# A change to a kernel

A Trainium2 kernel in raw Bass. Each change is traced through the code before it is run; then its result is given, and at the end why.

## The inputs

From the reference program:

~~~python
kernel_name = 'mk_gps_d2_gnn_r8_21a7ee'
~~~

The reference program's inputs, by name, type and shape:

~~~text
x: float32 [1250, 512]
src: int32 [20000]
dst: int32 [20000]
edge_attr_8: float32 [20000, 8]
L0_gnn_ln_g: float32 [512]
L0_gnn_ln_b: float32 [512]
L0_gnn_Wq: float32 [512, 512]
L0_gnn_bq: float32 [512]
L0_gnn_Wk: float32 [512, 512]
L0_gnn_bk: float32 [512]
L0_gnn_Wv: float32 [512, 512]
L0_gnn_bv: float32 [512]
L0_gnn_W1: float32 [512, 512]
L0_gnn_b1: float32 [512]
L0_gnn_W2: float32 [512, 512]
L0_gnn_b2: float32 [512]
L0_mix_Wqkv: float32 [1536, 512]
L0_mix_Wout: float32 [512, 512]
L0_mix_bout: float32 [512]
L0_ffn_Wg: float32 [512, 8]
L0_ffn_bg: float32 [8]
L0_ffn_W1: float32 [8, 512, 256]
L0_ffn_b1: float32 [8, 256]
L0_ffn_W2: float32 [8, 256, 512]
L0_ffn_b2: float32 [8, 512]
L1_gnn_W1l: float32 [512, 512]
L1_gnn_b1l: float32 [512]
L1_gnn_W1r: float32 [512, 512]
L1_gnn_W2l: float32 [512, 512]
L1_gnn_b2l: float32 [512]
L1_gnn_W2r: float32 [512, 512]
L1_gnn_ln1_w: float32 [512]
L1_gnn_ln1_b: float32 [512]
L1_gnn_ln2_w: float32 [512]
L1_gnn_ln2_b: float32 [512]
L1_mix_Wq: float32 [512, 512]
L1_mix_Wk: float32 [512, 512]
L1_mix_Wv: float32 [512, 512]
L1_mix_Wo: float32 [512, 512]
L1_mix_bo: float32 [512]
L1_mix_proj: float32 [266, 64]
L1_ffn_Wg: float32 [512, 16]
L1_ffn_bg: float32 [16]
L1_ffn_We: float32 [16, 512, 512]
L1_ffn_be: float32 [16, 512]
~~~

## The kernel

This version passes the check below. Parts that the changes do not touch are left out, as marked.

~~~python
from collections import namedtuple
from contextlib import ExitStack
import concourse.bass as bass
from concourse import mybir
import numpy as np
P = 128
N = 1250
D = 512
E = 20000
H = 8
HD = D // H
NT = 10
NP = NT * P
LAST = N - (NT - 1) * P
KC = D // P
# ... lines 16 to 23 left out
HI, LO = 80, 16
# ... lines 25 to 45 left out
def constants():
# ... lines 47 to 54 left out
    first = h % (P // LO) == 0
    c[:HI, 352:432] = (g[:, None] == g[None, :]) & (h[:, None] < h[None, :])
    c[:HI, 432:512] = g[:, None] == g[None, :]
    c[:HI, 512:592] = first[:, None] & (g[:, None] < g[None, :])
    c[:HI, 592:603] = first[:, None] & (g[:, None] < np.arange(11)[None, :])
# ... lines 60 to 66 left out
class Build:
# ... lines 68 to 71 left out
    def over(self, name, new, shape, dt=F32, words=0):
        return self.nc.alloc_sbuf_tensor_at(f"s{self.stage}_{new}", shape, dt, offset=self.where[name] + 4 * words)
    def tools(self, ctx, sems):
# ... lines 75 to 82 left out
        s = namedtuple("Semaphores", sems)(*[self.semaphore(f"{n}_{self.stage}") for n in sems.split()])
# ... lines 84 to 88 left out
    def semaphore(self, name):
        self.held.append(self.nc.alloc_semaphore(name))
        return self.held[-1]
# ... lines 92 to 104 left out
    def take(self):
        n, k = self.n, len(self.banks)
        self.n += 1
        if n >= k:
            self.pe.wait_ge(self.free, n - k + 1)
        return self.banks[n % k]
    def done(self, ins):
        ins.then_inc(self.full, 1)
# ... lines 113 to 115 left out
    def take(self):
        self.n += 1
        self.eng.wait_ge(self.full, self.n)
        return self.banks[(self.n - 1) % len(self.banks)]
    def done(self, ins):
        ins.then_inc(self.free, 1)
    def all_done(self):
        self.eng.wait_ge(self.free, self.n)
def product(nc, dst, lhs, rhs, first=True, last=True):
    for i, (x, y) in enumerate(zip(lhs, rhs)):
        ins = nc.tensor.matmul(dst, x, y, start=first and i == 0, stop=last and i == len(lhs) - 1)
    return ins
def product3(nc, dst, lh, ll, rh, rl):
    return product(nc, dst, lh + ll + lh, rh + rh + rl)
def tile(x, t):
    return [x[:, c, t * P:(t + 1) * P] for c in range(x.shape[1])]
def chunks(w, c0=0, cw=D):
    return [w[:, c, c0:c0 + cw] for c in range(w.shape[1])]
def transposes(nc, fill, rows, ident, t0, nt, c):
    dst = fill.take()
    for t in range(nt):
        last = nc.tensor.transpose(dst[:, t * P:(t + 1) * P], rows[:, t0 + t, c * P:(c + 1) * P], ident)
    fill.done(last)
# ... lines 139 to 186 left out
def bcast(v, parts=P):
    return v.rearrange("(a n) -> a n", a=1).broadcast_to([parts, v.shape[0]])
def prepare(b, top):
# ... lines 190 to 199 left out
    b.xnT = psb("xnT", [P, KC, NP])
# ... lines 201 to 216 left out
    with ExitStack() as ctx:
# ... lines 218 to 220 left out
        w_in = [b.semaphore(f"w_in{i}") for i in range(2)]
        kv_out = [b.semaphore(f"kv_out{i}") for i in range(4)]
# ... lines 223 to 242 left out
        before = sb("before", [EP, EP], BF16)
# ... lines 244 to 313 left out
        def _(act):
            n = [0]
            def take():
                n[0] += 1
                act.wait_ge(s.tp, n[0])
                return bank[(n[0] - 1) % 4]
# ... lines 320 to 338 left out
            for t0, nt in GRP:
                for c in range(KC):
# ... lines 341 to 343 left out
                    nc.scalar.activation(b.xnT[:, c, cols], src[:, 0:nt * P], ACT.Copy).then_inc(s.tp_free, 1)
        @block.vector
        def _(dve):
# ... lines 347 to 390 left out
            link(v.scalar_tensor_tensor(out=cum, in0=cum, scalar=off[:, 2:3], in1=hist, op0=ALU.add, op1=ALU.subtract))
# ... lines 392 to 394 left out
            v.tensor_tensor(base[1], by_tile, base[0], ALU.subtract).then_inc(s.based, 1)
# ... lines 396 to 458 left out
        def _(pe):
            n, m = [0], [0]
            def take():
                n[0] += 1
                if n[0] > 4:
                    pe.wait_ge(s.tp_free, n[0] - 4)
                return bank[(n[0] - 1) % 4]
            def fill():
# ... lines 467 to 495 left out
            def places(g):
                for t0, k in GROUPS[g]:
                    dst = fill()
# ... lines 499 to 511 left out
            for g in range(2, len(GROUPS)):
# ... lines 513 to 516 left out
                for i, t in fills_after(g):
                    if t < 0:
                        pe.wait_ge(w_in[i], 32)
                    dst = fill()
# ... lines 521 to 524 left out
def linear_attention(b, top):
    nc, a, cst = b.nc, b.a, b.cst
    ident = cst[:, 0:128]
    with ExitStack() as ctx:
        sb, ps, s = b.tools(ctx, "fa fa_free fd fd_free kmax kexp qsub qexp qn v_in krow qT_in ctx_in cv ca "
                                "dst_oh dst_ps dst_sb deg_out deg_in degmax q_in xh xl wh wl")
        w_in = [b.semaphore(f"mw_in{i}") for i in range(2)]
        sb("w_reg", [P, 2 * KC * D])
        w = [b.over("w_reg", f"w{i}", [P, KC, D], F32, i * KC * D) for i in range(2)]
        wl = [b.over("w_reg", f"wl{i}", [P, KC, D], F32R, i * KC * D) for i in range(2)]
# ... lines 535 to 548 left out
        xh, xl = b.over("qT", "xh", [P, KC, NP], F32R), b.over("xnT", "xl", [P, KC, NP], F32R)
# ... lines 550 to 568 left out
        def _(sp):
# ... lines 570 to 579 left out
            sp.wait_ge(s.fd, NT)
            sp.wait_ge(s.fa, 6 * KC + NT)
            sp.dma_start(b.q_rows[:, :, :], b.q_dram.rearrange("(t p) d -> p t d", p=P)).then_inc(s.q_in, 16)
            sp.wait_ge(s.fa, 9 * KC + NT)
# ... lines 584 to 595 left out
        def _(pe):
            na, nd = [0], [0]
            def fill_a():
                n = na[0]
                na[0] += 1
                if n >= 4:
                    pe.wait_ge(s.fa_free, n - 3)
# ... lines 603 to 611 left out
            def rows(dst, wi, t, sem):
                pe.wait_ge(s.wl, wi + 1)
                product3(nc, dst[:, :], tile(xh, t), tile(xl, t), chunks(wh[wi]), chunks(wl[wi])).then_inc(sem, 1)
            pe.wait_ge(b.wk_in, 16)
            for n, (c0, cw) in enumerate(CH):
                for m in range(KC):
                    dst = fill_a()
                    for c in range(KC):
                        last = nc.tensor.matmul(dst[:, 0:cw], wk[:, c, m * P:(m + 1) * P], b.xnT[:, c, c0:c0 + cw],
                                                start=(c == 0), stop=(c == KC - 1))
                    last.then_inc(s.fa, 1)
# ... lines 623 to 628 left out
            for t in range(NT):
                pe.wait_ge(s.xl, min(t // 4, 2) + 1)
                rows(fill_d(), 0, t, s.fd)
                rows(fill_a(), 1, t, s.fa)
            for m in range(KC):
                pe.wait_ge(s.kexp, m + 1)
                for t0, nt in GRP:
# ... lines 636 to 638 left out
                    last.then_inc(s.fa, 1)
            for t0, nt in GRP:
                pe.wait_ge(s.qn, t0 + nt)
                for m in range(KC):
# ... lines 643 to 645 left out
                    last.then_inc(s.fa, 1)
            pe.wait_ge(s.v_in, NT)
            pe.wait_ge(s.krow, 3 * KC)
            for m in range(KC):
# ... lines 650 to 653 left out
                last.then_inc(s.fd, 1)
            pe.wait_ge(s.qT_in, 3 * KC)
            for m in range(KC):
                pe.wait_ge(s.ctx_in, m + 1)
                for c0, cw in CH:
                    dst = fill_a()
                    nc.tensor.matmul(dst[:, 0:cw], cx[:, m, :], qT[:, m, c0:c0 + cw], start=True, stop=True).then_inc(s.fa, 1)
# ... lines 661 to 663 left out
        def _(act):
            n = [0]
            def empty(out, shape, sem):
                act.wait_ge(s.fa, n[0] + 1)
# ... lines 668 to 671 left out
                nc.scalar.activation(out, src, ACT.Copy).then_inc(s.fa_free, 1)
            link = chain(act, s.ca)
            for c0, cw in CH:
                nc.scalar.activation(xh[:, :, c0:c0 + cw], b.xnT[:, :, c0:c0 + cw], ACT.Copy).then_inc(s.xh, 1)
# ... lines 676 to 691 left out
            act.wait_ge(s.fa_free, n[0])
# ... lines 693 to 696 left out
            act.wait_ge(s.fa_free, n[0])
# ... lines 698 to 701 left out
            act.wait_ge(s.fa_free, n[0])
            act.sem_inc(s.qT_in, 3 * KC)
            for m in range(KC):
                for c0, cw in CH:
                    empty(b.xnT[:, m, c0:c0 + cw], cw, None)
            act.wait_ge(s.fa_free, n[0])
        @block.vector
        def _(dve):
# ... lines 710 to 725 left out
            def x_low(n):
                c0, cw = CH[n]
                dve.wait_ge(s.xh, n + 1)
                dve.wait_ge(s.fa, KC * (n + 1))
                nc.vector.tensor_tensor(xl[:, :, c0:c0 + cw], b.xnT[:, :, c0:c0 + cw], xh[:, :, c0:c0 + cw],
                                        ALU.subtract).then_inc(s.xl, 1)
            x_low(0)
            dve.wait_ge(s.dst_ps, 1)
            nc.vector.tensor_copy(deg_hl[:, :], bank[7][:3 * HB, 0:3 * LB]).then_inc(s.dst_sb, 1)
            for i in range(2):
                dve.wait_ge(s.wh, i + 1)
                nc.vector.tensor_tensor(wl[i][:, :, :], w[i][:, :, :], wh[i][:, :, :], ALU.subtract).then_inc(s.wl, 1)
            x_low(1)
            x_low(2)
            for m in range(KC):
                dve.wait_ge(s.fa_free, 2 * KC + m + 1)
# ... lines 742 to 750 left out
            for t in range(NT):
                dve.wait_ge(s.fd, t + 1)
                link(nc.vector.tensor_reduce(hm[:, t, 0, :], heads(bank[4 + t % 4][:, :]), AX.X, ALU.max))
                nc.vector.tensor_tensor(heads(q[:, t, :]), heads(bank[4 + t % 4][:, :]), each(hm[:, t, 0, :]),
                                        ALU.subtract).then_inc(s.qsub, 1)
# ... lines 756 to 762 left out
            for m in range(KC):
                dve.wait_ge(s.fd, NT + m + 1)
# ... lines 765 to 783 left out
def edge_scores(b, top):
# ... lines 785 to 792 left out
    b.last_stored = b.semaphore("last_stored")
# ... lines 794 to 802 left out
    b.w12_in = b.semaphore("w12_in")
    b.w1T, b.w2 = b.over("AT", "w1T", [P, KC, D], F32, KC * NP), b.over("AT", "w2", [P, KC, D], F32, KC * (NP - D))
    with ExitStack() as ctx:
        QUADS = -(-TILES // 4)
        sb, ps, s = b.tools(ctx, "identb ids idsT dist away ohT qe prod red wv_in vs vs_free v_sb")
        arrived = [b.semaphore(f"k_in{i}") for i in range(KB)]
# ... lines 809 to 814 left out
        v_out = [b.semaphore(f"v_out{i}") for i in range(2)]
# ... lines 816 to 937 left out
def edge_softmax(b, top):
# ... lines 939 to 944 left out
    b.v_arrived = [b.semaphore(f"v_in{i}") for i in range(VB)]
    with ExitStack() as ctx:
# ... lines 947 to 952 left out
        T = sb("T", [P, G, P])
# ... lines 954 to 975 left out
        def _(dve):
# ... lines 977 to 1023 left out
            def subtract(n):
                g0, g1 = third(n)
                dve.wait_ge(s.fin, n + 1)
                v.tensor_tensor(by_group(g0, g1), Wg[:, g0:g1, :, :].rearrange("p g h t -> p t (g h)"),
                                bank[3 + n][:, 0:(g1 - g0) * P].rearrange("p (x t) -> p t x", t=16), ALU.subtract).then_inc(s.less, 1)
            carry(0)
            carry(1)
            subtract(0)
            carry(2)
            subtract(1)
            subtract(2)
# ... lines 1035 to 1040 left out
        def _(pe):
# ... lines 1042 to 1054 left out
            def fold(m):
                dst = fw.take()
                lhs = chunks(b.w1T, m * P, P) if m < KC else [b1[:, c, :] for c in range(KC)]
                fw.done(product(nc, dst[:, :], lhs, chunks(b.w2)))
# ... lines 1059 to 1113 left out
def edge_sums(b, top):
    nc = b.nc
    with ExitStack() as ctx:
# ... lines 1117 to 1120 left out
        sb("parts", [P, 3 * KC * D])
        b.where_parts = b.where["parts"]
        part_of = lambda i, n, dt: b.over("parts", n, [P, KC, D], dt, i * KC * D)
# ... lines 1124 to 1158 left out
        def _(dve):
            link = chain(dve, s.cv)
            nc.vector.memset(zeros[:, :], 0.0).then_inc(s.zeroed, 1)
            def split(k, step):
# ... lines 1163 to 1167 left out
                elif step == 1:
                    ins = nc.vector.tensor_tensor(rest[:, :, :], w, w3[:, :, 0:H], ALU.subtract)
                elif step == 2:
                    ins = nc.vector.tensor_copy(w3[:, :, H:2 * H], rest[:, :, :])
                else:
                    ins = nc.vector.tensor_tensor(w3[:, :, 2 * H:3 * H], rest[:, :, :], w3[:, :, H:2 * H], ALU.subtract)
# ... lines 1174 to 1176 left out
            def low_part(n):
# ... lines 1178 to 1180 left out
                whole, high, low = ((b.w12, w12h, w12l), (wo, woh, wol))[i]
                nc.vector.tensor_tensor(low[:, c, :], whole[:, c, :], high[:, c, :], ALU.subtract)
# ... lines 1183 to 1268 left out
def attention_out(b, top):
# ... lines 1270 to 1278 left out
    b.wall_in = b.semaphore("wall_in")
    with ExitStack() as ctx:
        sb, ps, s = b.tools(ctx, "fa fa_free fd fd_free fv fv_half fv_free lg lg_free pf pf_free b_in listed routed g_in normed biased stats sd scaled xf cv cp "
# ... lines 1282 to 1288 left out
        b.wl = b.over("w12", "wl", [P, KC, D])
        wr_in = b.over("wr_in", "wr_rest", [P, 3, D])
        b.wr = [b.over("b12", "wr_first", [P, D])[:, :]] + [wr_in[:, i, :] for i in range(3)]
        bias, bout = b.over("wr_in", "bias", [P, 1, D]), b.over("b1", "bout", [P, D])
        mixh, mixl = b.over("wr_in", "mixh", [P, KC, P], F32R, D), b.over("xnT", "mixl", [P, KC, NP], F32R)
# ... lines 1294 to 1319 left out
        x_in = [b.semaphore(f"x_in{i}") for i in range(XB)]
        y_out = [b.semaphore(f"y_out{i}") for i in range(YB)]
        over = lambda name, shape, words: b.over("xnT", name, shape, F32, words)
# ... lines 1323 to 1331 left out
        vals, R0, mixT = b.vals, b.R0, b.xnT
# ... lines 1333 to 1336 left out
        def _(sp):
# ... lines 1338 to 1347 left out
            for t in range(NT):
                if t == NT - 1:
                    sp.wait_ge(s.fd, NT)
                    for e in range(EARLY, EXP0):
                        expert_in(sp, b, e)
                sp.wait_ge(s.xf, t + 1)
                sp.dma_start(b.x_rows[t * P:(t + 1) * P, :], vals[:, t, :]).then_inc(s.kept if t < 6 else s.stored, 16)
            for k in range(BLOCKS):
                sp.wait_ge(z.ysb, k + 1)
                sp.dma_start(y_slots[k * P:(k + 1) * P, :], y[k % YB][:, :]).then_inc(y_out[k % YB], 16)
                if k == 2:
                    sp.wait_ge(s.routed, 1)
                    sp.dma_start(b.wl[:, :, :], row_chunks(a["L1_gnn_W1lT"])).then_inc(z.wl_in, 16)
                    for c in range(KC):
                        sp.dma_start(b.wr[c], a["L1_gnn_W1rT"][c * P:(c + 1) * P, :]).then_inc(z.wl_in, 16)
# ... lines 1363 to 1366 left out
        def _(pool):
            link = chain(pool, s.cp)
            def mixed(t):
# ... lines 1370 to 1374 left out
                nc.gpsimd.tensor_tensor(mixl[:, :, t * P:(t + 1) * P], x, mixh[:, :, :], ALU.subtract).then_inc(s.mixl, 1)
# ... lines 1376 to 1395 left out
        def _(dve):
# ... lines 1397 to 1405 left out
            full = Emptier(dve, bank[3:5], s.fd, s.fd_free)
            turned_v = Emptier(dve, bank[0:2], s.fv_half, s.fv_free)
            def low(t):
                src = turned_v.take()
                if t >= 2:
                    dve.wait_ge(s.fd, t - 1)
                turned_v.done(v.tensor_tensor(vTl[t % 2][:, :, :], src[:, :].rearrange("p (c n) -> p c n", c=KC), vTh[t % 2][:, :, :],
                                              ALU.subtract))
            low(0)
            low(1)
# ... lines 1416 to 1465 left out
            for t in range(NT):
                if t + 2 < NT:
                    weigh(nc, b, t + 2).then_inc(s.normed, 1)
                if t:
                    norm.scales(dve, link, t - 1)
                    if t + 1 < NT:
                        low(t + 1)
# ... lines 1473 to 1491 left out
            nblk, upto, first = (per_e[:, k, :] for k in range(3))
# ... lines 1493 to 1496 left out
            link(v.tensor_tensor(first, upto, nblk, ALU.subtract))
            link(v.tensor_tensor(pick[:, :, :], two[:, :, :, :].rearrange("p t k e -> p (t k) e"), first.unsqueeze(1).broadcast_to([P, 2 * NT, EXP0]),
# ... lines 1499 to 1519 left out
            link(v.tensor_tensor(b.best[:, :, :], top8[:, :, 0:2], top8[:, :, 0:1].broadcast_to([P, NT, 2]), ALU.subtract))
            v.tensor_tensor(lgs[:, :, :], lgs[:, :, :], top8[:, :, 0:1].broadcast_to([P, NT, EXP0]), ALU.subtract).then_inc(s.shifted, 1)
# ... lines 1522 to 1552 left out
        def _(act):
            turned_v = Emptier(act, bank[0:2], s.fv, s.fv_half)
            full = Emptier(act, bank[2:3], s.fa, s.fa_free)
            def high(t):
                src = turned_v.take()
                if t >= 2:
                    act.wait_ge(s.fd, t - 1)
                turned_v.done(nc.scalar.activation(vTh[t % 2][:, :, :], src[:, :].rearrange("p (c n) -> p c n", c=KC), ACT.Copy))
            high(0)
            high(1)
            for t in range(NT + 1):
                if t:
                    norm.apply(act, vals[:, t - 1, :], R0[:, t - 1, :], t - 1).then_inc(s.xf, 1)
                    src = full.take()
                    full.done(nc.scalar.activation(mixT[:, :, (t - 1) * P:t * P], src[:, :].rearrange("p (c n) -> p c n", c=KC), ACT.Copy))
                if t + 2 < NT:
                    high(t + 2)
# ... lines 1570 to 1600 left out
        def _(pe):
            fv = Filler(pe, bank[0:2], s.fv, s.fv_free)
            fa = Filler(pe, bank[2:3], s.fa, s.fa_free)
            fd = Filler(pe, bank[3:5], s.fd, s.fd_free)
            def turn(fill, t):
                dst = fill.take()
                for c in range(KC):
                    last = nc.tensor.transpose(dst[:, c * P:(c + 1) * P], vals[:, t, c * P:(c + 1) * P], ident)
                fill.done(last)
            def logits(t):
                pe.wait_ge(s.fa_free, t + 1)
                if t >= 2:
                    pe.wait_ge(s.lg_free, t - 1)
                product(nc, lgb[t % 2][:, 0:EXP0], tile(mixT, t), chunks(wg, 0, EXP0)).then_inc(s.lg, 1)
# ... lines 1615 to 1624 left out
            for t in range(NT + 2):
# ... lines 1626 to 1631 left out
                if t < NT:
                    dst = fd.take()
                    pe.wait_ge(s.mixl, t + 1)
                    xh, xl = chunks(mixh, 0, P), tile(mixl, t)
                    product(nc, dst[:, :], xh + xl + xh, chunks(woh) * 2 + chunks(wol), last=False).then_inc(s.wo_used, 1)
                    pe.wait_ge(s.fv_free, t + 1)
                    xh, xl = chunks(vTh[t % 2], 0, P), chunks(vTl[t % 2], 0, P)
                    fd.done(product(nc, dst[:, :], xh + xl + xh, chunks(w12h) * 2 + chunks(w12l), first=False))
# ... lines 1640 to 1642 left out
                if 1 <= t <= NT:
                    pe.wait_ge(s.xf, t)
                    turn(fa, t - 1)
# ... lines 1646 to 1686 left out
                    pe.wait_ge(z.ysb, k - 1)
                for m in range(2):
                    last = nc.tensor.matmul(secb[k % 2][:, :], hT[k % 2][:, m, :],
                                            b.wall[:, bass.ds(of[k], 1), 2 * D + m * D:2 * D + (m + 1) * D].rearrange("p e n -> p (e n)"),
                                            start=(m == 0), stop=(m == 1))
                last.then_inc(z.sec, 1)
            turn_x(0)
            turn_x(1)
            pe.wait_ge(b.wall_in, 16 * (2 * EXP0 + 1))
            hidden(0)
            for k in range(BLOCKS):
                turn_h(k)
                if k + 1 < BLOCKS:
                    hidden(k + 1)
                if k + 2 < BLOCKS:
                    turn_x(k + 2)
                second(k)
            for r in regs:
                pe.free_register(r)
    b.route.close()
    b.fold.close()
def sage(b, top):
    nc, a, cst = b.nc, b.a, b.cst
    ident = cst[:, 0:128]
    with ExitStack() as ctx:
        sb, ps, s = b.tools(ctx, "fa fa_free fy fy_half fy_free fd fd_free stats sd scaled xn z_in hn hw hb h1 cv  "
                                "mid at_in w_in b_in lnv_in x3a wv_in wk_in whi wll wrl xf xlo x_out xh xl wvh wvl wkh wkl fv fv_free b2_in c24 cbt cbs b_hi b_st bb bbs acc")
        sb("w_reg", [P, 5 * D])
        wl, wr = b.wl, b.wr
        vec = sb("vec", [P, 3, D])
        h = sb("h", [P, NT, D])
        y_hi, y_lo = sb("y_hi", [P, NT, D], F32R), sb("y_lo", [P, NT, D], F32R)
        xhi = [sb(f"xhi{i}", [P, KC, P], F32R) for i in range(2)]
        xlo = [b.over("xnT", f"xlo{i}", [P, KC, P], F32R, (8 + i) * D) for i in range(2)]
        wlh, wrh = (b.over("xnT", n, [P, KC, D], F32R, k * KC * D) for k, n in enumerate(("wlh", "wrh")))
        wll = b.over("w_reg", "wll", [P, KC, D], F32R)
        wr_low = b.over("wr_in", "wr_low", [P, 3, D], F32R)
        wrl = [b.over("w_reg", "wrl_first", [P, D], F32R, KC * D)[:, :]] + [wr_low[:, i, :] for i in range(3)]
        xT_in = [b.semaphore(f"xT_in{i}") for i in range(len(CH))]
        xT_dram = nc.dram_tensor("xT_dram", (P, KC, NP), F32).ap()
        rdeg = sb("rdeg", [P, NT])
        norm = RowNorm(nc, sb, "n", s.stats, s.sd, s.scaled)
        bank = [ps(f"bank{i}", [P, D]) for i in range(8)]
        R0, xn, xnT, AT = b.R0, b.vals, b.xnT, b.AT
        GB = 4
        g_in = [b.semaphore(f"g_in{i}") for i in range(GB)]
        yg = [h[:, 6 + i, :] for i in range(GB)]
        E3 = 3 * EXP0
        b2 = b.over("y_lo", "b2", [E3, D], F32, 6 * D)
        combT = b.over("y_lo", "combT", [E3, NP], F32R, 7 * D)
        comb3 = b.over("y_lo", "comb3", [P, NT, E3], F32R, 7 * D + NP)
        b2_hi, b2_parts = b.over("y_hi", "b2_hi", [E3, D], F32R, 8 * D), b.over("y_hi", "b2_parts", [E3, D], F32R, 9 * D)
        third = sb("third", [E3, 1])
        T = [P, KC, NP]
        xh, xl = b.xh, b.xl = b.over("h", "xh", T, F32R), b.over("xnT", "xl", T, F32R)
# ... lines 1742 to 1747 stand in the diff
        LEFT = NT * (H * VW - D)
        wkl = b.wkl = b.over("y_lo", "wkl", [P, KC, D], F32R, LEFT)
        b.where_xh, b.where_v32 = b.where["h"], b.where["y_hi"]
        b.where_wkl, b.where_wkh = b.where["y_lo"] + 4 * LEFT, b.where["y_lo"] + 4 * (LEFT + H * M)
        wkh = b.wkh = b.over("y_lo", "wkh", [P, KC, D], F32R, LEFT + H * M)
        A32 = b.over("AT", "A32", [P, NT, NP])
        VEC = (("L1_gnn_b1l", "L1_gnn_ln1_w", "L1_gnn_ln1_b"), ("L1_gnn_b2l", "L1_gnn_ln2_w", "L1_gnn_ln2_b"))
        block = ctx.enter_context(nc.Block())
        @block.sync
        def _(sp):
            for i in range(3):
                sp.dma_start(b2[i * EXP0:(i + 1) * EXP0, :], a["L0_ffn_b2"]).then_inc(s.b2_in, 16)
            few = sp.value_load(b.few[0:1, 0:1], min_val=0, max_val=1)
            with sp.If(few == 0):
# ... lines 1762 to 1770 stand in the diff
                        sp.dma_start(wr[c], a["L1_gnn_W2rT"][c * P:(c + 1) * P, :]).then_inc(s.w_in, 16)
                else:
                    sp.wait_ge(s.acc, 4)
# ... lines 1774 to 1785 stand in the diff
            sp.dma_start(wk[:, :, :], row_chunks(a["L1_mix_Wk"])).then_inc(s.wk_in, 16)
        @block.tensor
        def _(pe):
            fa = Filler(pe, bank[:2], s.fa, s.fa_free)
            fy = Filler(pe, bank[2:4], s.fy, s.fy_free)
            fd = Filler(pe, bank[4:6], s.fd, s.fd_free)
            few = pe.value_load(b.few[0:1, 0:1], min_val=0, max_val=1)
            for n, (t0, nt) in enumerate(GRP):
                pe.wait_ge(s.c24, 3)
                if n == 2:
                    pe.wait_ge(s.cbs, 1)
                for t in range(nt):
                    last = nc.tensor.transpose(bank[6 + n % 2][:E3, t * P:(t + 1) * P], comb3[:, t0 + t, :].bitcast(F32), ident)
                last.then_inc(s.cbt, 1)
            pe.wait_ge(s.cbs, 3)
            pe.wait_ge(s.b_st, 1)
            def expert_bias(t):
                if t >= 2:
                    pe.wait_ge(s.bbs, t - 1)
                nc.tensor.matmul(bank[6 + t % 2][:, :], combT[:, t * P:(t + 1) * P], b2_parts[:, :], start=True, stop=True).then_inc(s.bb, 1)
            expert_bias(0)
            expert_bias(1)
            def turn(layer, t):
                pe.wait_ge((s.xn, s.h1)[layer], t + 1)
                dst = fa.take()
                for c in range(KC):
                    last = nc.tensor.transpose(dst[:, c * P:(c + 1) * P], (xn, h)[layer][:, t, c * P:(c + 1) * P], ident)
# ... lines 1813 to 1827 stand in the diff
                for yes, A, dt in ((1, AT, F32R), (0, A32, F32)):
                    fd.n, fa.n = n, m
                    with pe.If(few == yes):
                        if not yes:
                            pe.wait_ge(s.at_in, 16)
                        for t in range(NT):
                            dst = fd.take()
                            fd.done(product(nc, dst[:, :], [A[:, k, t * P:(t + 1) * P] for k in range(NT) for _ in range(2)],
                                            [y[:, k, :].bitcast(dt) for k in range(NT) for y in (y_hi, y_lo)]))
# ... lines 1837 to 1855 stand in the diff
            for t in range(NT):
                pe.wait_ge(s.xl, min(t // 4, len(CH) - 1) + 1)
                dst = fv.take()
                fv.done(product3(nc, dst[:, :], tile(xh, t), tile(xl, t), chunks(wvh), chunks(wvl)))
        @block.scalar
        def _(act):
            fa = Emptier(act, bank[:2], s.fa, s.fa_free)
# ... lines 1863 to 1873 stand in the diff
            def w_high(c):
                nc.scalar.activation(wlh[:, c, :] if c < KC else wrh[:, c - KC, :], wl[:, c, :] if c < KC else wr[c - KC], ACT.Copy
                                     ).then_inc(s.whi, 1)
# ... lines 1877 to 1887 stand in the diff
                    norm.apply(act, xn[:, t, :], R0[:, t, :], t).then_inc(s.xn, 1)
                    rows_in(t)
                if t >= 2:
                    y_high(t - 2)
            for layer, rows in ((0, h), (1, xn)):
                if layer:
                    for t in range(NT):
                        y_high(t)
# ... lines 1896 to 1902 stand in the diff
                    if t:
# ... lines 1904 to 1910 stand in the diff
                        h_in((t - 6) // 2)
                    if layer and t in (2, 3):
                        act.wait_ge(s.wv_in, 16)
                        for c in range(2 * t - 4, 2 * t - 2):
                            nc.scalar.activation(wvh[:, c, :], wv[:, c, :], ACT.Copy).then_inc(s.wvh, 1)
                    if layer and 4 <= t < 4 + len(CH):
                        act.wait_ge(xT_in[t - 4], 16)
                        c0, cw = CH[t - 4]
                        nc.scalar.activation(xh[:, :, c0:c0 + cw], xnT[:, :, c0:c0 + cw], ACT.Copy).then_inc(s.xh, 1)
            fv = Emptier(act, bank[6:8], s.fv, s.fv_free)
            for t in range(NT):
                src = fv.take()
                fv.done(nc.scalar.activation(v32[:, t, :, 0:HD], src[:, :].rearrange("p (h d) -> p h d", h=H), ACT.Copy))
                if t == 1:
                    act.wait_ge(s.wk_in, 16)
                if t in (1, 2):
                    for c in range(2 * t - 2, 2 * t):
                        nc.scalar.activation(wkh[:, c, :], wk[:, c, :], ACT.Copy).then_inc(s.wkh, 1)
        @block.vector
        def _(dve):
            v = nc.vector
            link = chain(dve, s.cv)
            fy = Emptier(dve, bank[2:4], s.fy_half, s.fy_free)
            fd = Emptier(dve, bank[4:6], s.fd, s.fd_free)
            v.tensor_copy(comb3[:, :, 0:EXP0], b.comb[:, :, :]).then_inc(s.c24, 1)
            dve.wait_ge(s.c24, 1)
            v.tensor_tensor(comb3[:, :, EXP0:2 * EXP0], b.comb[:, :, :], comb3[:, :, 0:EXP0], ALU.subtract).then_inc(s.c24, 1)
            v.tensor_copy(comb3[:, :, 2 * EXP0:E3], comb3[:, :, 0:EXP0]).then_inc(s.c24, 1)
# ... lines 1939 to 1947 stand in the diff
                    dve.wait_ge(s.fd, 2 * NT + t - 1)
                v.tensor_tensor(xlo[t % 2][:, :, :], xf[:, :, :], xhi[t % 2][:, :, :], ALU.subtract).then_inc(s.xlo, 1)
            def y_low_and_z(layer, t):
                src = fy.take()
                fy.done(v.tensor_tensor(y_lo[:, t, :], src[:, :], y_hi[:, t, :], ALU.subtract))
                if t == 0:
                    dve.wait_ge(s.b_in, 16 * (layer + 1))
                src = fd.take()
                fd.done(v.tensor_tensor((h, xn)[layer][:, t, :], src[:, :], vec[:, 0, :], ALU.add))
                dve.wait_ge(s.fd_free, fd.n)
                dve.sem_inc(s.z_in, 1)
            def expert_sums(t):
                for k in range(2):
                    n = 2 * t + k
                    dve.wait_ge(g_in[n % GB], 16 * (n // GB + 1))
                    if k:
                        dve.wait_ge(s.acc, n)
                    v.scalar_tensor_tensor(out=R0[:, t, :], in0=yg[n % GB], scalar=b.best[:, t, k:k + 1], in1=R0[:, t, :],
                                           op0=ALU.mult, op1=ALU.add).then_inc(s.acc, 1)
                dve.wait_ge(s.acc, 2 * t + 2)
                dve.wait_ge(s.bb, t + 1)
                v.tensor_tensor(R0[:, t, :], R0[:, t, :], bank[6 + t % 2][:, :], ALU.add).then_inc(s.bbs, 1)
                dve.wait_ge(s.bbs, t + 1)
# ... lines 1971 to 1976 stand in the diff
                    y_low_and_z(0, t - 2)
            for layer, out in ((0, h), (1, xn)):
                if layer:
                    for t in range(NT):
                        if t:
                            y_low_and_z(1, t)
                        if 1 <= t and t + 2 < NT:
                            h_low(t + 2)
                dve.wait_ge(s.lnv_in, 32 * (layer + 1))
                for t in range(NT + 3):
                    if t < NT:
                        src = fd.take()
                        fd.done(v.scalar_tensor_tensor(out=out[:, t, :], in0=src[:, :], scalar=rdeg[:, t:t + 1], in1=out[:, t, :],
                                                       op0=ALU.mult, op1=ALU.add))
                        fd.all_done()
                        norm.stats(dve, link, out[:, t, :], NT * (layer + 1) + t)
                    if 1 <= t <= NT:
                        norm.scales(dve, link, NT * (layer + 1) + t - 1)
                    if layer and 5 <= t < 5 + len(CH):
                        c0, cw = CH[t - 5]
                        dve.wait_ge(s.xh, t - 4)
                        v.tensor_tensor(xl[:, :, c0:c0 + cw], xnT[:, :, c0:c0 + cw], xh[:, :, c0:c0 + cw], ALU.subtract).then_inc(s.xl, 1)
                    if layer and t in (3, 4):
                        for c in range(2 * t - 6, 2 * t - 4):
                            dve.wait_ge(s.wvh, c + 1)
                            v.tensor_tensor(wvl[:, c, :], wv[:, c, :], wvh[:, c, :], ALU.subtract).then_inc(s.wvl, 1)
                    if 2 <= t <= NT + 1:
                        dve.wait_ge(s.hn, layer * NT + t - 1)
                        v.tensor_tensor(out[:, t - 2, :], out[:, t - 2, :], vec[:, 1, :], ALU.mult).then_inc(s.hw, 1)
                    if t == NT + 2 and layer == 0:
                        h_low(2)
                        y_low_and_z(1, 0)
                    if t >= 3 and layer == 0:
                        dve.wait_ge(s.hb, t - 2)
                        v.scalar_tensor_tensor(out=h[:, t - 3, :], in0=h[:, t - 3, :], scalar=0.0, in1=xn[:, t - 3, :],
                                               op0=ALU.max, op1=ALU.add).then_inc(s.h1, 1)
                    if layer == 0 and t in (7, 9):
                        h_low((t - 7) // 2)
            for c in range(KC):
                dve.wait_ge(s.wkh, c + 1)
# ... lines 2017 to 2030 stand in the diff
                    nc.gpsimd.tensor_tensor(wrl[c - KC], wr[c - KC], wrh[:, c - KC, :], ALU.subtract).then_inc(s.wrl, 1)
            def biased(layer, t):
                pool.wait_ge(s.hw, layer * NT + t + 1)
                out = (h, xn)[layer][:, t, :]
                nc.gpsimd.tensor_tensor(out, out, vec[:, 2, :], ALU.add).then_inc(s.hb, 1)
            pool.wait_ge(s.lnv_in, 32)
            for t in range(NT):
                biased(0, t)
                if 2 <= t < 2 + KC:
                    w_low(2 * t - 4)
                    w_low(2 * t - 3)
            for t in range(NT):
                pool.wait_ge(s.h1, t + 1)
                nc.gpsimd.tensor_tensor(R0[:, t, :], R0[:, t, :], h[:, t, :], ALU.add).then_inc(s.mid, 1)
            pool.wait_ge(s.lnv_in, 64)
            for t in range(NT + 1):
                if t < NT:
                    biased(1, t)
                if t:
                    pool.wait_ge(s.hb, NT + t)
                    pool.wait_ge(s.mid, t)
                    nc.gpsimd.tensor_tensor(R0[:, t - 1, :], R0[:, t - 1, :], xn[:, t - 1, :], ALU.add).then_inc(s.x3a, 1)
def performer(b, top):
    nc, a, cst = b.nc, b.a, b.cst
    ident = cst[:, 0:128]
    EPS = 1e-4
    NORM = float(HD) ** -0.25
    VW = HD + 1
    with ExitStack() as ctx:
        sb, ps, s = b.tools(ctx, "w_in whs wls wos p_in p_zero ones_in bo biased cv "
                                "fs fs_free fk fk_free sqs sq_used dg_free qin "
                                "km km_act km_dve kept gm gx gx_free kbias ek ekb ctx_in ct ct_free kb_ps kb_in "
                                "dq dq_free kmx qbias rden scaled tq tq_free used oq_half oq_free fo fo_free o_in scr "
                                "g_in stats sd normed xf added tr tr_half tr_free sums mean lgp idx sc ex gate gp weh wel be_in fe fe_free y out_s")
        T = [P, KC, NP]
        kf = b.over("AT", "kf", T, F32)
        wst = b.over("AT", "wst", [P, KC, D], F32, KC * NP)
        sb("E0", [P, H * M])
        sb("sq_reg", [P, 4 * M])
        pj = sb("pj", [P, 2, M])
        sb("gap", [P, 8 * D - (H + 6) * M - 4])
        sb("xh_reg", [P, KC * NP])
        sb("v_reg", [P, NT * H * VW])
        xh, xl, v32 = b.xh, b.xl, b.v32
        assert b.where["xh_reg"] == b.where_xh and b.where["v_reg"] == b.where_v32
        qp = [b.over("vals", f"qp{i}", [P, 3, D], F32, i * 3 * D) for i in range(2)]
        cx = b.over("v_reg", "cx", [P, 36, HD])
        heads_of = lambda x, cw, i: x[:cw, 12 * i:12 * i + 12, :].rearrange("p (q b) d -> p q b d", b=3)[:, :, 0:3:2, :]
        placed = lambda x, cw, i, h: x[:cw, 12 * i + 3 * (h // 2) + h % 2:12 * i + 3 * (h // 2) + h % 2 + 2, :].rearrange("p b d -> p (b d)")
        sb("E1", [P, H * M])
        cT, ks = sb("cT", [P, H, M]), sb("ks", [P, H, M])
        assert b.where["E1"] == b.where_wkl and b.where["cT"] == b.where_wkh
        WH = [b.wkh, b.over("E0", "WqH", [P, KC, D], F32R), b.over("E1", "WoH", [P, KC, D], F32R)]
        WL = [b.wkl, b.over("E1", "WqL", [P, KC, D], F32R), b.over("cT", "WoL", [P, KC, D], F32R)]
        sq = [b.over("sq_reg", f"sq{i}", [P, D], F32, i * D) for i in range(2)]
        eq = [b.over("E0", "ef0", [P, 4, M]), b.over("E0", "ef1", [P, 4, M], F32, 4 * M), b.over("sq_reg", "ef2", [P, 4, M])]
# ... lines 2087 to 2092 left out
        we_in = [b.semaphore(f"we_in{c}") for c in range(KC)]
        wg, bg, be = sb("wg", [P, KC, EXP1]), sb("bg", [1, EXP1]), sb("be", [P, D])
# ... lines 2095 to 2107 left out
        xf = b.over("AT", "xf", [P, NT, D])
        fh, fl = b.over("AT", "fh", T, F32R, KC * NP), b.over("xnT", "fl", T, F32R)
# ... lines 2110 to 2148 left out
        def _(pool):
            g = nc.gpsimd
            g.memset(pj[:, :, :], 0.0).then_inc(s.p_zero, 1)
            def split(i):
# ... lines 2153 to 2155 left out
                g.tensor_tensor(WL[i + 1][:, :, :], wst[:, :, :], WH[i + 1][:, :, :], ALU.subtract).then_inc(s.wls, 1)
# ... lines 2157 to 2159 left out
            def piece(c):
                if c < KC:
                    g.tensor_copy(WH[2][:, c, :], wst[:, c, :]).then_inc(s.wos, 1)
                else:
                    pool.wait_ge(s.wos, c - KC + 1)
                    last = g.tensor_tensor(WL[2][:, c - KC, :], wst[:, c - KC, :], WH[2][:, c - KC, :], ALU.subtract)
# ... lines 2166 to 2179 left out
            pool.wait_ge(s.xf, 2)
            g.tensor_tensor(acc[:, :], xf[:, 0, :], xf[:, 1, :], ALU.add).then_inc(s.added, 1)
            for t in range(2, NT - 1):
                pool.wait_ge(s.xf, t + 1)
                pool.wait_ge(s.added, t - 1)
                g.tensor_tensor(acc[:, :], acc[:, :], xf[:, t, :], ALU.add).then_inc(s.added, 1)
# ... lines 2186 to 2192 left out
        def _(pe):
            fs = Filler(pe, bank[0:4], s.fs, s.fs_free)
            dg = Filler(pe, bank[7:8], s.sq_used, s.dg_free)
            def transposed(i, x, nsq):
# ... lines 2197 to 2207 left out
                for k in range(KC * len(CH)):
                    m, (c0, cw) = k // len(CH), CH[k % len(CH)]
                    dst = fs.take()
                    fs.done(product3(nc, dst[:, 0:cw], chunks(WH[i], m * P, P), chunks(WL[i], m * P, P),
                                     chunks(xh, c0, cw), chunks(xl, c0, cw)))
# ... lines 2213 to 2298 left out
            for t in range(NT + 2):
                if t < NT:
                    dst = fo.take()
                    fo.done(product3(nc, dst[:, :], tile(xh, t), tile(xl, t), chunks(WH[2]), chunks(WL[2])))
                if t == NT + 1:
                    pe.wait_ge(s.xf, NT)
                    for c in range(KC):
                        last = nc.tensor.matmul(sums[:, c, 0:1], xf[:LAST, NT - 1, c * P:(c + 1) * P], ones[:LAST, 0:1], start=True, stop=True)
# ... lines 2307 to 2310 left out
                if t >= 2:
                    pe.wait_ge(s.xf, t - 1)
                    dst = tr.take()
                    for c in range(KC):
                        last = nc.tensor.transpose(dst[:, c * P:(c + 1) * P], xf[:, t - 2, c * P:(c + 1) * P], ident)
# ... lines 2316 to 2318 left out
            product(nc, bank[6][0:1, 0:EXP1], [mean[:, c:c + 1] for c in range(KC)], chunks(wg, 0, EXP1)).then_inc(s.lgp, 1)
# ... lines 2320 to 2338 left out
        def _(act):
# ... lines 2340 to 2380 left out
            for k in range(len(GH) + 3):
# ... lines 2382 to 2389 left out
                if k >= 3:
                    t0, nt, h = GH[k - 3]
                    if h % 2:
                        act.wait_ge(s.used, 2 * NT + k - 2)
                        f(xh[:, h // 2, t0 * P:(t0 + nt) * P], bank[6 + ((k - 3) // 2) % 2][:, 0:nt * P], ACT.Copy).then_inc(s.oq_half, 1)
# ... lines 2395 to 2402 left out
            for t in range(NT + 3):
                if t < NT:
                    norm.root(act, t)
                if 1 <= t <= NT:
                    norm.apply(act, xf[:, t - 1, :], R0[:, t - 1, :], t - 1).then_inc(s.xf, 1)
# ... lines 2408 to 2417 left out
        def _(dve):
# ... lines 2419 to 2450 left out
            v.tensor_scalar(kb[:, :, :], diag[:, 0, :, :], -1.0, g1[:, 1:2], ALU.mult, ALU.subtract).then_inc(s.kbias, 1)
# ... lines 2452 to 2462 left out
            for k in range(len(GH) + 3):
# ... lines 2464 to 2474 left out
                if k < len(GH):
                    t0, nt, h = GH[k]
                    for t in range(t0, t0 + nt):
# ... lines 2478 to 2481 left out
                        v.tensor_tensor(qb[:, t, h:h + 1], qmax[:, t, h:h + 1], diag[:, 1, t, h:h + 1], ALU.subtract).then_inc(s.qbias, 1)
                if k >= 3:
                    t0, nt, h = GH[k - 3]
                    if h % 2:
                        src = oq.take()
                        cols = slice(t0 * P, (t0 + nt) * P)
                        oq.done(v.tensor_tensor(xl[:, h // 2, cols], src[:, 0:nt * P], xh[:, h // 2, cols], ALU.subtract))
            fo = Emptier(dve, bank[0:4], s.fo, s.fo_free)
            tr = Emptier(dve, turned, s.tr_half, s.tr_free)
            def low():
                src = tr.take()
                cols = slice((tr.n - 1) * P, tr.n * P)
                tr.done(v.tensor_tensor(fl[:, :, cols], src[:, :].rearrange("p (c n) -> p c n", c=KC), fh[:, :, cols], ALU.subtract))
            for t in range(NT):
# ... lines 2496 to 2502 left out
                if 3 <= t < NT - 1:
                    low()
            norm.scales(dve, link, NT - 1)
            low()
            low()
# ... lines 2508 to 2510 left out
            low()
# ... lines 2512 to 2515 left out
            v.tensor_scalar(sc[:, 1, :], sc[:, 0, :], mx8[:, 0:1], None, ALU.subtract).then_inc(s.sc, 1)
            low()
# ... lines 2518 to 2522 left out
            for c in range(KC):
                dve.wait_ge(s.weh, c + 1)
                v.tensor_tensor(wel[:, c, :], wes[:, c, :], weh[:, c, :], ALU.subtract).then_inc(s.wel, 1)
# ... lines 2526 to 2567 left out
~~~

## The check

Each version is built for the chip and then run in the instruction-level simulator with its race detector on. The run must end, and the outputs must be finite and agree with the reference within bounds. A version can fail by a data race, a semaphore race, a deadlock, NaN or inf, wrong values, a read of memory that it has not written, or a refusal by the build. The simulator fills memory that was never written with NaN and refuses most reads of bytes that still belong to an earlier tile. The race detector takes semaphore waits and drains, with what follows from them, as order. Queue order serves between TensorE's matmuls and transposes, except in the row-tile case below; on another engine it does not order a compute instruction's write after an earlier compute instruction's read, whatever the distance. It also counts as data races, when nothing orders them, two engines on one PSUM bank and 32-partition quadrant, reads included; two matmuls from different row tiles of one tiling mode into one bank and quadrant; and two Pool instructions in which different Q7 cores both read or both write the same 16 partitions, the cores being counted from each operand's start partition. A wait on an engine's compute instruction covers its earlier compute instructions. Most reads of SBUF or PSUM bytes last written under another tensor's name are refused, padding included.

## Change 1, to the kernel above

~~~diff
--- before.py
+++ after.py
@@ -1742,6 +1742,8 @@
         wv, wvl = b.over("w_reg", "wv", [P, KC, D]), b.over("w_reg", "wvl", [P, KC, D], F32R)
         wvh = sb("wvh", [P, KC, D], F32R)
         xf = b.over("wvh", "xf", [P, KC, P])
+        x_out = [b.semaphore(f"x_out{i}") for i in range(2)]
+        xw = [b.over("vec", f"xw{i}", [P, KC, P], F32, (1 + i) * D) for i in range(2)]
         wk = b.over("AT", "wk", [P, KC, D], F32, 2 * KC * NP)
         VW = HD + 1
         v32 = b.v32 = b.over("y_hi", "v32", [P, NT, H, VW])
@@ -1762,9 +1764,6 @@
                 sp.dma_start(A32[:, :, :], b.AT_dram).then_inc(s.at_in, 16)
             for i in range(2):
                 if i:
-                    for t in range(NT):
-                        sp.wait_ge(s.fa_free, t + 1)
-                        sp.dma_start(xT_dram[:, :, t * P:(t + 1) * P], xnT[:, :, t * P:(t + 1) * P]).then_inc(s.x_out, 16)
                     sp.wait_ge(s.z_in, NT)
                     sp.dma_start(wl[:, :, :], row_chunks(a["L1_gnn_W2lT"])).then_inc(s.w_in, 16)
                     for c in range(KC):
@@ -1774,12 +1773,18 @@
                 sp.dma_start(vec[:, 0, :], bcast(a[VEC[i][0]])).then_inc(s.b_in, 16)
                 if i:
                     sp.wait_ge(s.h1, NT)
+                else:
+                    for t in range(NT):
+                        sp.wait_ge(s.xf, t + 1)
+                        sp.dma_start(xT_dram[:, :, t * P:(t + 1) * P], xw[t % 2][:, :, :]).then_inc(x_out[t % 2], 16)
+                    for w in range(2):
+                        sp.wait_ge(x_out[w], 16 * NT // 2)
+                    sp.wait_ge(s.xlo, NT)
                 for j in (1, 2):
                     sp.dma_start(vec[:, j, :], bcast(a[VEC[i][j]])).then_inc(s.lnv_in, 16)
             sp.wait_ge(s.fd, 3 * NT)
             sp.dma_start(wv[:, :, :], row_chunks(a["L1_mix_Wv"])).then_inc(s.wv_in, 16)
-            sp.wait_ge(s.x_out, 16 * NT)
-            sp.wait_ge(s.xlo, NT)
+            sp.wait_ge(s.xlo, 2 * NT)
             for i, (c0, cw) in enumerate(CH):
                 sp.dma_start(xnT[:, :, c0:c0 + cw], xT_dram[:, :, c0:c0 + cw]).then_inc(xT_in[i], 16)
             sp.wait_ge(s.fd, 4 * NT)
@@ -1813,15 +1818,15 @@
                 fa.done(last)
                 if layer == 0 and t + 2 < NT:
                     expert_bias(t + 2)
-            def whole(fill, t, w):
-                pe.wait_ge(s.fa_free, t + 1)
+            def parts(layer, fill, t, high, low, low_sem):
+                pe.wait_ge(s.fa_free, NT * layer + t + 1)
                 dst = fill.take()
-                fill.done(product(nc, dst[:, :], tile(xnT, t), w))
-            def parts(fill, t, high, low):
-                pe.wait_ge(s.fa_free, NT + t + 1)
-                pe.wait_ge(s.xlo, t + 1)
-                dst = fill.take()
-                fill.done(product3(nc, dst[:, :], chunks(xhi[t % 2], 0, P), chunks(xlo[t % 2], 0, P), high, low))
+                xh, xl = chunks(xhi[t % 2], 0, P), chunks(xlo[t % 2], 0, P)
+                product(nc, dst[:, :], xh, high, last=False)
+                pe.wait_ge(s.xlo, NT * layer + t + 1)
+                product(nc, dst[:, :], xl, high, first=False, last=False)
+                pe.wait_ge(low_sem, KC * (layer + 1))
+                fill.done(product(nc, dst[:, :], xh, low, first=False))
             def aggregate(layer):
                 pe.wait_ge(s.fy_free, NT * (layer + 1))
                 n, m = fd.n, fa.n
@@ -1837,19 +1842,19 @@
                             if layer == 0 and t in (5, 6):
                                 turn(1, t - 5)
             turn(0, 0)
+            pe.wait_ge(s.whi, 2 * KC)
             for t in range(NT):
-                whole(fy, t, chunks(wl))
+                parts(0, fy, t, chunks(wlh), chunks(wll), s.wll)
                 if t + 1 < NT:
                     turn(0, t + 1)
-                whole(fd, t, wr)
+                parts(0, fd, t, chunks(wrh), wrl, s.wrl)
             aggregate(0)
-            pe.wait_ge(s.wll, KC)
+            pe.wait_ge(s.whi, 4 * KC)
             for t in range(NT):
                 if t and t + 1 < NT:
                     turn(1, t + 1)
-                parts(fy, t, chunks(wlh), chunks(wll))
-                pe.wait_ge(s.wrl, KC)
-                parts(fd, t, chunks(wrh), wrl)
+                parts(1, fy, t, chunks(wlh), chunks(wll), s.wll)
+                parts(1, fd, t, chunks(wrh), wrl, s.wrl)
             aggregate(1)
             fv = Filler(pe, bank[6:8], s.fv, s.fv_free)
             pe.wait_ge(s.wvl, KC)
@@ -1863,11 +1868,17 @@
             fy = Emptier(act, bank[2:4], s.fy, s.fy_half)
             def rows_in(t):
                 src = fa.take()
-                fa.done(nc.scalar.activation(xnT[:, :, t * P:(t + 1) * P], src[:, :].rearrange("p (c n) -> p c n", c=KC), ACT.Copy))
+                if t >= 2:
+                    act.wait_ge(s.xlo, t - 1)
+                    act.wait_ge(x_out[t % 2], 16 * (t // 2))
+                nc.scalar.activation(xw[t % 2][:, :, :], src[:, :].rearrange("p (c n) -> p c n", c=KC), ACT.Copy).then_inc(s.xf, 1)
+                if t >= 2:
+                    act.wait_ge(s.fd, t - 1)
+                fa.done(nc.scalar.activation(xhi[t % 2][:, :, :], src[:, :].rearrange("p (c n) -> p c n", c=KC), ACT.Copy))
             def h_in(t):
                 src = fa.take()
                 if t:
-                    act.wait_ge(s.xlo, t)
+                    act.wait_ge(s.xlo, NT + t)
                 nc.scalar.activation(xf[:, :, :], src[:, :].rearrange("p (c n) -> p c n", c=KC), ACT.Copy).then_inc(s.xf, 1)
                 act.wait_ge(s.fd, 2 * NT + t - 1 if t >= 2 else NT)
                 fa.done(nc.scalar.activation(xhi[t % 2][:, :, :], src[:, :].rearrange("p (c n) -> p c n", c=KC), ACT.Copy))
@@ -1877,11 +1888,15 @@
             def y_high(t):
                 src = fy.take()
                 fy.done(nc.scalar.activation(y_hi[:, t, :], src[:, :], ACT.Copy))
+            for c in range(KC):
+                w_high(c)
             act.wait_ge(s.b2_in, 48)
             nc.scalar.activation(b2_hi[:, :], b2[:, :], ACT.Copy).then_inc(s.b_hi, 1)
             for n, (t0, nt) in enumerate(GRP):
                 act.wait_ge(s.cbt, n + 1)
                 nc.scalar.activation(combT[:, t0 * P:(t0 + nt) * P], bank[6 + n % 2][:E3, 0:nt * P], ACT.Copy).then_inc(s.cbs, 1)
+            for c in range(KC, 2 * KC):
+                w_high(c)
             for t in range(NT + 2):
                 if t < NT:
                     norm.root(act, t)
@@ -1896,7 +1911,7 @@
                         if t + 2 < NT:
                             h_in(t + 2)
                     act.wait_ge(s.mid, NT)
-                    act.wait_ge(s.xlo, NT)
+                    act.wait_ge(s.xlo, 2 * NT)
                 for t in range(NT + 1):
                     if t < NT:
                         norm.root(act, NT * (layer + 1) + t)
@@ -1904,7 +1919,6 @@
                         norm.apply(act, rows[:, t - 1, :], rows[:, t - 1, :], NT * (layer + 1) + t - 1).then_inc(s.hn, 1)
                     if layer == 0 and 2 <= t < 2 + KC:
                         act.wait_ge(s.w_in, 16 * (KC + 1))
-                        act.wait_ge(s.x_out, 16 * NT)
                         w_high(2 * t - 4)
                         w_high(2 * t - 3)
                     if layer == 0 and t in (6, 8):
@@ -1939,9 +1953,17 @@
             link(v.tensor_scalar(third[:, :], cst[:E3, 603:604], 2.0 * EXP0, -1.0, ALU.is_ge, ALU.mult))
             link(v.tensor_scalar(rdeg[:, :], b.deg[:, :], 1.0, None, ALU.max))
             link(v.reciprocal(rdeg[:, :], rdeg[:, :]))
+            for c in range(KC):
+                dve.wait_ge(s.whi, c + 1)
+                v.tensor_tensor(wll[:, c, :], wl[:, c, :], wlh[:, c, :], ALU.subtract).then_inc(s.wll, 1)
             dve.wait_ge(s.b_hi, 1)
             v.scalar_tensor_tensor(out=b2_parts[:, :], in0=b2_hi[:, :], scalar=third[:, 0:1], in1=b2[:, :], op0=ALU.mult,
                                    op1=ALU.add).then_inc(s.b_st, 1)
+            def x_low(t):
+                dve.wait_ge(s.fa_free, t + 1)
+                if t >= 2:
+                    dve.wait_ge(s.fd, t - 1)
+                v.tensor_tensor(xlo[t % 2][:, :, :], xw[t % 2][:, :, :], xhi[t % 2][:, :, :], ALU.subtract).then_inc(s.xlo, 1)
             def h_low(t):
                 dve.wait_ge(s.fa_free, NT + t + 1)
                 if t >= 2:
@@ -1971,6 +1993,9 @@
             for t in range(NT + 2):
                 if t < NT:
                     expert_sums(t)
+                if 1 <= t <= NT:
+                    x_low(t - 1)
+                if t < NT:
                     norm.stats(dve, link, R0[:, t, :], t)
                     norm.scales(dve, link, t)
                 if t >= 2:
@@ -2017,14 +2042,22 @@
                 v.tensor_tensor(wkl[:, c, :], wk[:, c, :], wkh[:, c, :], ALU.subtract).then_inc(s.wkl, 1)
         @block.gpsimd
         def _(pool):
+            def right_low(c):
+                pool.wait_ge(s.whi, KC + c + 1)
+                nc.gpsimd.tensor_tensor(wrl[c], wr[c], wrh[:, c, :], ALU.subtract).then_inc(s.wrl, 1)
             for n in range(2 * NT):
                 if n >= GB:
                     pool.wait_ge(s.acc, n - GB + 1)
                 nc.gpsimd.indirect_dma_start(out=yg[n % GB], out_offset=None, in_=b.y_slots,
                                              in_offset=bass.IndirectOffsetOnAxis(ap=b.pos[:, n // 2, n % 2:n % 2 + 1], axis=0)
                                              ).then_inc(g_in[n % GB], 16)
+                if n == GB - 1:
+                    right_low(0)
+                    right_low(1)
+                if n in (GB, GB + 1):
+                    right_low(n - GB + 2)
             def w_low(c):
-                pool.wait_ge(s.whi, c + 1)
+                pool.wait_ge(s.whi, 2 * KC + c + 1)
                 if c < KC:
                     nc.gpsimd.tensor_tensor(wll[:, c, :], wl[:, c, :], wlh[:, c, :], ALU.subtract).then_inc(s.wll, 1)
                 else:
~~~

### Trace

**Step 1. Hunks in order.**
- Allocation: a list `x_out` of two semaphores; `xw[0]`, `xw[1]` laid over `vec` at words D and 2D.
- Sync, `i == 1`: the `xnT` to `xT_dram` loop goes.
- Sync, `i == 0`: a loop stores `xw[t % 2]` to `xT_dram`, waits for both `x_out` and `s.xlo` NT, then loads `vec[:, 1:3]`. The late wait becomes `s.xlo` 2·NT.
- PE: `whole` goes; `parts` serves both layers, in three pieces with waits on `s.xlo` and `low_sem` between. `s.whi` is awaited at 8 and 16.
- ACT: `rows_in` writes `xw` and `xhi`; eight `w_high` calls run at the start; `h_in` waits shift by NT; an `x_out` wait goes.
- DVE: a `wll` loop, `x_low`, and its call at iterations 1 to 10.
- Pool: `right_low` among the gathers; `w_low` counts shift by 2·KC.

**Step 2. Do the `xw` bytes fit, and who else uses them?**
`vec` is [P, 3, D]. Each `xw` has KC·P = 512 = D words, so they are rows 1 and 2. The bias load touches row 0 only. Rows 1 and 2 are loaded after `sp.wait_ge(x_out[w], 16 * NT // 2)`, which is 80 = 5 stores × 16, and after `s.xlo` NT, which covers DVE's reads. The xf waits cover ACT's writes. Later readers, DVE on row 1 and Pool on row 2, wait for `lnv_in` 32 and read under the name `vec`, which the DMA wrote last.

**Step 3. Reuse of `xw`, `xhi`, `xlo` in layer 0.**
At t = 0 and 1 nothing earlier in the stage used them. At t = 2, ACT waits `s.xlo` 1, so `x_low(0)` has read `xw[0]` and `xhi[0]`. It waits `x_out[0]` 16, so store 0 has landed. It waits `s.fd` 1 before `xhi[0]`, and PE reads `xhi[0]` last in the fd product of t = 0. At t = 9 the values are 8, 64 and 8: stores 1, 3, 5, 7 on `x_out[1]` give 64. Only one store per semaphore is in flight, which the Trainium skill's DMA page asks for: one semaphore per in-flight slot.
`x_low(t)` waits `s.fa_free` t+1. The increment is on the `xhi` copy, and under the check a wait on it covers the earlier `xw` copy. Its write of `xlo[t % 2]` waits `s.fd` t−1, the last reader two trips back.

**Step 4. Does the new loop deadlock?**
PE order is turn 0, fy0, turn 1, fd0, fy1, turn 2, fd1, and so on. `fy0` needs `xlo` 1. DVE gives it at iteration 1, after `expert_sums(1)`, which needs `bb` 2, issued before turn 0. Turn 1 needs `xn` 2, which follows from `scales(1)` after `x_low(0)`.
DVE iteration 2: `expert_sums(2)` needs `bb` 3 from turn 0; `x_low(1)` needs `rows_in(1)`, hence turn 1, hence fy0, already possible. Then `y_low_and_z(0, 0)` needs fd0, which needs `wrl` 4.
Middle, iteration 5: `x_low(4)` needs turn 4, behind fy3, which needs `xlo` 4 from iteration 4. ACT's `rows_in(4)` needs `xlo` 3 and `fd` 3, both earlier. fy3 takes a bank freed by `y_low_and_z(0, 1)`, iteration 3.
Last: iteration 10 runs `x_low(9)` after `rows_in(9)`; fy9 and fd9 then finish, and iterations 10 and 11 drain rows 8 and 9. On ACT, `y_high(t-2)` follows `rows_in(t)`, whose turn needs only `scales(t)`, issued before DVE's `y_low_and_z(0, t-2)`. No cycle forms.
SP loads row 0 before its store loop, gated by `s.acc` 4, reached at DVE iteration 1. It reaches the stores in time for `rows_in(2)`.

**Step 5. Could the weight split stall at the start?**
ACT gives `whi` 1 to 4 with no wait. DVE's `wll` loop needs just those. `b_hi` follows on ACT, then `b_st` on DVE. ACT's copies of `combT` need `cbt`, which needs `c24` 3, set before the `wll` loop. Then come `whi` 5 to 8. Pool issues gathers 0 to 3, then waits `whi` 5 and 6; after gathers 4 and 5 it runs `right_low(2)` and `right_low(3)`. Those gathers need `acc` 1 and 2, from iteration 0, whose gathers are already issued. `wrl` 4 arrives.

**Step 6. In-place `wr_low`.**
`wr_low` has the address of `wr_rest`, so `right_low(1..3)` overwrites `wr`. ACT reads it first: `pool.wait_ge(s.whi, KC + c + 1)`. Next, the layer 1 DMA writes under `wr_rest` again, after `s.z_in` NT. That chain passes DVE, `fd` 10, and PE's waits on `wll` 4 and `wrl` 4, so every reader of `wl`, `wr`, `wll` and `wrl` is done. The layer 1 `w_high` rereads bytes last written by that DMA, after `w_in`.

**Step 7. Is the removed ACT wait on `x_out` missed?**
It kept layer 1 `w_high` off `xnT` while stores read it. Stores now read `xw`. The remaining hazard is layer 0's use of `wlh` and `wrh`; `w_in` follows `z_in` NT, which covers PE, DVE and Pool. That closes it.

**Step 8. Shared semaphores.**
`s.wll` gets 4 from DVE, then 4 from Pool. Pool's fifth follows `whi` 9, which follows `w_in`, hence all PE waits for 4. PE waits for 8 in layer 1. `whi` ends at 16 and `w_low(7)` waits for 16. `s.xf` is awaited only by SP, up to 10, while ACT alone raises it.

**Step 9. Layer change.**
`h_in(0)` rewrites `xhi[0]` after `s.fd` NT, which implies `xlo` 10. `h_in(1)` waits `xlo` 11, the read of `xf` by `h_low(0)`. Before `wvh` replaces `xf`, ACT waits `xlo` 20. The final `xnT` load waits `fd` 3·NT and `xlo` 2·NT; `xT_dram` is complete because the same queue waited for `x_out` at 80.

**Step 10. PE groups and operands.**
Start is set only on the first matmul, stop only on the last; each group has its own bank, and turns or expert bias use others. The low terms are the usual xl·high and xh·low. GpSimd reads and writes SBUF only. Rounded-plus-rest precision is what layer 1 already uses within bounds.

**Step 11. Unseen lines.**
The wait for `z.wl_in` and the places of `b.comb`, `b.pos` and `b.best` are left out. PE read `wl` with no wait here before, which points to a wait inside the previous stage.

**Step 12. Forecast.**
No fault remains. The riskiest new access is the `xw` overlay in `vec`, closed by the waits on `x_out` at 80 and `s.xlo` at NT. The version is expected to pass.

Verdict before the run: it passes the check (chance of passing: 82 in 100).

### Result

The version passed the check. It also gave the right result on a Trainium2 chip.

## Why change 1 passed

A near version failed with a semaphore race:

~~~text
SemaphoreRace: Activation (I-22999) waits for semaphore $134 x_out_15 >= 16, which can be met by SP (I-21107) (incremented it to 16) and also by SP (I-21109) (incremented it to 32): on hardware the wait may pass after either.
~~~

From that version to this one:

~~~diff
--- before.py
+++ after.py
@@ -1743,4 +1743,5 @@
         wvh = sb("wvh", [P, KC, D], F32R)
         xf = b.over("wvh", "xf", [P, KC, P])
+        x_out = [b.semaphore(f"x_out{i}") for i in range(2)]
         xw = [b.over("vec", f"xw{i}", [P, KC, P], F32, (1 + i) * D) for i in range(2)]
         wk = b.over("AT", "wk", [P, KC, D], F32, 2 * KC * NP)
@@ -1776,6 +1777,7 @@
                     for t in range(NT):
                         sp.wait_ge(s.xf, t + 1)
-                        sp.dma_start(xT_dram[:, :, t * P:(t + 1) * P], xw[t % 2][:, :, :]).then_inc(s.x_out, 16)
-                    sp.wait_ge(s.x_out, 16 * NT)
+                        sp.dma_start(xT_dram[:, :, t * P:(t + 1) * P], xw[t % 2][:, :, :]).then_inc(x_out[t % 2], 16)
+                    for w in range(2):
+                        sp.wait_ge(x_out[w], 16 * NT // 2)
                     sp.wait_ge(s.xlo, NT)
                 for j in (1, 2):
@@ -1869,5 +1871,5 @@
                 if t >= 2:
                     act.wait_ge(s.xlo, t - 1)
-                    act.wait_ge(s.x_out, 16 * (t - 1))
+                    act.wait_ge(x_out[t % 2], 16 * (t // 2))
                 nc.scalar.activation(xw[t % 2][:, :, :], src[:, :].rearrange("p (c n) -> p c n", c=KC), ACT.Copy).then_inc(s.xf, 1)
                 if t >= 2:
~~~

The tightest place is the reuse of `xw[t % 2]`: ACT rewrites a slot that an SP store to `xT_dram` may still be reading. At t = 2, stores 0 and 1 can both be in flight, since SP gates them only with `sp.wait_ge(s.xf, t + 1)`.

The near version counted both on one `s.x_out` and waited `16 * (t - 1)`, which is 16 at t = 2. Its message says the wait for 16 "can be met by" one SP instruction (to 16) "and also by" another (to 32). These are stores 0 and 1: only the store loop raised `s.x_out`, and its first two increments bring it to 16 and 32. The DMA skill page states the rule: when two DMAs in flight share a semaphore, a wait that counts only the earlier one can pass too soon, because increments of the later one can fill the count; one semaphore per in-flight slot.

Here `act.wait_ge(x_out[t % 2], 16 * (t // 2))` waits 16 at t = 2 and 64 at t = 9. On each semaphore, store t + 2 is issued after `s.xf` t + 3, which ACT raises only after waiting for store t. So only one increment can meet each wait.

The same semaphores, at 80 each, with `sp.wait_ge(s.xlo, NT)`, hold the load of `vec` rows 1 and 2 off the `xw` bytes. The version also gave the right result on a chip.

The trace in hindsight. Step 3 decided it: it counted 16 at t = 2 and 64 at t = 9 and noted that only one store per semaphore is in flight, the property the near version lacked. Step 12 ranked the later `vec` load as the riskiest access instead.

Step 4 is false in "whose turn needs only `scales(t)`". On the PE queue turn t also stands behind fy of t − 1, which waits for `s.xlo` t, and it takes a bank through `fa.take()`. `x_low(t - 1)` is issued before `scales(t)` in the same DVE iteration, so its conclusion stands.

Step 11 rested on a guess about the left-out wait for the loads of `wl` and `wr`; the pass settles that in this version ACT and Pool read loaded weights.

To carry over. When stores from alternating buffers gate the buffers' reuse, check that any store on the same semaphore whose increments a wait does not count is issued only after that wait or after the stores it counts have completed, as one completion semaphore per buffer allows here, so that no other store's increments can meet the wait in their place.
